# A change to a kernel

A Trainium2 kernel in raw Bass. Each change is traced through the code before it is run; then its result is given, and at the end why.

## The inputs

The reference program's inputs, by name, type and shape:

~~~text
x: float32 [8, 112, 256]
ctx_1024: float32 [8, 375, 256]
g_xattn: float32 [2]
g_ffn: float32 [2]
L0_xattn_Wq: float32 [256, 256]
L0_xattn_Wkv: float32 [256, 512]
L0_xattn_Wp: float32 [256, 256]
L0_xattn_bp: float32 [256]
L0_xattn_ln_g: float32 [16]
L0_xattn_ln_b: float32 [16]
L0_ffn_weight: float32 [256, 256]
L0_ffn_aux_weight1: float32 [256, 256]
L0_ffn_aux_weight2: float32 [256, 256]
L0_ffn_bias: float32 [256]
L1_xattn_Wq1: float32 [256, 512]
L1_xattn_Wk1: float32 [256, 512]
L1_xattn_Wv1: float32 [256, 512]
L1_xattn_Wk2: float32 [256, 512]
L1_xattn_Wv2: float32 [256, 512]
L1_xattn_Wo: float32 [512, 256]
L1_xattn_bo: float32 [256]
L1_ffn_gate_w: float32 [8, 256]
L1_ffn_gate_up_proj: float32 [8, 2048, 256]
L1_ffn_down_proj: float32 [8, 256, 1024]
~~~

## The kernel

This version passes the check below. Parts that the changes do not touch are left out, as marked.

~~~python
import itertools
import numpy as np
import concourse.bass as bass
from concourse import mybir
from contextlib import ExitStack
F = mybir.dt.float32
FR = mybir.dt.float32r
I32 = mybir.dt.int32
U32 = mybir.dt.uint32
ALU = mybir.AluOpType
ACT = mybir.ActivationFunctionType
AX = mybir.AxisListType
NB, NQ, NC, D = 8, 112, 375, 256
H0, H1 = 16, 8
NT = NB * NQ
# ... lines 16 to 21 stand in the diff
        self.entries, self.ordinal, self.total = [], {}, {}
    def put(self, stage, *i):
        self.total[stage] = self.total.get(stage, 0) + 1
        self.ordinal[(stage, *i)] = self.total[stage]
        self.entries.append((stage, *i))
    def n(self, stage, *i):
        return self.ordinal[(stage, *i)]
class Engine:
    def __init__(self, eng):
        self.eng, self.met = eng, [{}]
    def wait_ge(self, sem, value):
        if self.met[-1].get(sem.name, 0) < value:
            self.eng.wait_ge(sem, value)
            self.met[-1][sem.name] = value
# ... lines 36 to 40 left out
def f_(ap):
    return ap.bitcast(F)
# ... lines 43 to 49 left out
    if stage in ("wo", "f2"):
        return "res", i[0] % NB, 2 if stage == "f2" else 1 if i[0] < NB else 3
    if stage in ("kp", "v"):
# ... lines 53 to 91 left out
def attention_order():
# ... lines 93 to 95 left out
    def at(time, *entry):
# ... lines 97 to 105 left out
    for k, stage in enumerate(("ff0", "ff0c", "ff1", "ff1c", "ff2", "ff2c")):
        at((9.5, 11.7, 16.5, 19.7, 21.5, 24.7)[k], stage)
    for q in range(NQUAD):
        for d, stage in QUAD:
            at(TQ * q + d, stage, q)
    pair_at = [T1 + TP * p if p < NPAIR - 4 else T1 + TP * (NPAIR - 4) + TL * (p - NPAIR + 4) for p in range(NPAIR)]
    for b in range(NB):
        for d, stage, *i in PREP1 if b else FIRST1:
            at(pair_at[4 * max(b - 1, 0)] + d, stage, b, *i)
    for p, (n, f) in enumerate(PAIRED):
        last = n == 2 * NB - 1
        for d, stage in PAIR_LAST if last else PAIR:
            at(pair_at[p] + d, stage, n, f)
        if f == H1 // 2 - 1:
            for d, stage, *i in TAIL_LAST if last else TAIL1:
                at(pair_at[p] + d, stage, n if stage in ("aT", "wo") else n - NB, *i)
    at(T1 + 5, "rconst")
    for d, c in SPLIT:
        at(pair_at[NPAIR - 4] + d, "split", 0, c)
    for _, _, entry in sorted(timed):
        order.put(*entry)
    return order
def expert_order():
    order = Order()
    put = order.put
    for x in range(2):
        for c in range(3):
            put("load", x, c)
    put("pair", 0)
    put("ahead", 0)
    put("pair", 1)
    for c in range(3):
        put("load", 2, c)
    put("xin", 0)
    units = [(x, dc) for x in range(NE) for dc in range(4)]
    for i in range(len(units) + 2):
# ... lines 142 to 147 stand in the diff
                    put("pair", x + 2)
        if 1 <= i <= len(units):
            put("hid", *units[i - 1])
        if i >= 2:
            p, pdc = units[i - 2]
            put("down", p, pdc)
            if pdc == 3:
                put("sent", p)
                put("over", p)
                put("oversent", p)
                if p + 1 < NE:
                    put("ahead", p + 1)
                if p + 3 < NE:
# ... lines 161 to 168 stand in the diff
    ctx = ExitStack()
    with ctx:
        def sb(name, shape, dt=F):
            return ctx.enter_context(nc.sbuf_tensor(name, shape, dt))
        sems = {}
        def s(name):
            if name not in sems:
                sems[name] = ctx.enter_context(nc.semaphore("s_" + name))
            return sems[name]
        def overlay(size, *groups):
            made = {}
            for group in groups:
                with ExitStack() as own:
                    for name, n, dt in group:
                        made[name] = own.enter_context(nc.sbuf_tensor(name, [128, n], dt))
            sb(groups[0][0][0] + "_all", [128, size])
            return made
        ps = ctx.enter_context(nc.psum_tensor("ps", [128, 8, 512], F))
        ident = sb("ident", [128, 128])
        X = sb("X", [NQ, NB, D])
        XN = sb("XN", [NQ, NB, ROW])
        st = sb("st", [NQ, NB, 6])
        mv = sb("mv", [NQ, NB, 2])
        ve = sb("ve", [NQ, NB])
        rstd = sb("rstd", [NQ, NB])
        mhalf = sb("mhalf", [128, 48])
        gt = sb("gt", [128, 4])
        tg = sb("tg", [128, 4])
        w1n = ("Wq1", "Wk1", "Wv1", "Wk2", "Wv2")
        B = overlay(30720,
                    [("CT", 6000, F)] + [(n, 1024, F) for n in w1n] +
                    [("KT0", 1504, F), ("QA0", 448, F), ("QB0", 448, F), ("V00", 1536, F), ("ZT", 1032, F),
                     ("_0", 2776, F), ("KN0", 2048, F), ("KN1", 2048, F), ("kraw", 1024, F), ("KT1", 1504, F),
                     ("QA1", 448, F), ("QB1", 448, F), ("V01", 1536, F), ("GB", 512, F), ("_5", 1264, F), ("WO", 1024, F)],
# ... lines 203 to 214 left out
        CT, ZT = tile("CT", 128, 2, 3000), tile("ZT", 128, 4 * ROW)
# ... lines 216 to 227 left out
        WS, XGf = overlay(3584, [("WS", 3584, F)], [("XGf", 2048, FR)]).values()
        XTf, XTo = overlay(1792, [("XT", 1792, F)], [("XTo", 1536, FR)]).values()
# ... lines 230 to 234 left out
        GW = sb("GW", [128, 2, NE])
        bias = sb("bias", [NQ, 3, D])
        PF = sb("P", [128, 5120])
        P = PF[0:NQ, 0:2048].rearrange("p (a b) -> p a b", a=4)
        PT = PF[:, 2048:4736].rearrange("p (a b) -> p a b", a=6)
        PQ = PF[0:125, 1088:5120].rearrange("p (a b) -> p a b", a=3)
        nm = sb("nm", [NQ, 4])
        rsum = sb("rsum", [NQ, 4])
        rinv = sb("rinv", [NQ, 4])
        sq = sb("sq", [125, 2, 512])
        ss = sb("ss", [125, 2, 32])
        sv = sb("sv", [125, 2, 32])
        sr = sb("sr", [125, 2, 32])
        rd = sb("rd", [NQ, 16])
        ob, aw, aT = S2[:, 512:960], S2[0:NQ, 1024:1536], S2[:, 1536:1984]
        FT, FC = (S2[:, o:o + 512].rearrange("p (a b) -> p a b", a=2) for o in (2048, 2560))
        tt = sb("tt", [NQ, 2, D])
        G, Bt = (B["GB"][0:NQ, i * 256:(i + 1) * 256] for i in range(2))
        R = {n: sb("r_" + n, [NQ, NB, NE]) for n in ("p", "e1", "o1", "e2", "o2", "p2", "m", "t", "u")}
        r1 = {n: sb("q_" + n, [NQ, NB]) for n in ("mx", "z", "v1", "v2", "a", "b", "s1", "s2", "d")}
        i1, i2 = sb("i1", [NQ, NB], U32), sb("i2", [NQ, NB], U32)
        cnt = sb("cnt", [NQ, NE + 1], I32)
        dec = sb("dec", [NQ, NE])
        ebase = sb("ebase", [NQ, NE])
        base_ = sb("base", [NQ, 2, NE])
        ebi = sb("ebi", [NQ, 2, NE], I32)
# ... lines 261 to 271 stand in the diff
            return bass.IndirectOffsetOnAxis(ap=rows_i[:, x, t_:t_ + 1], axis=0)
        def scatter(e, rows, src):
            return e.indirect_dma_start(ys, rows, src, None)
# ... lines 275 to 281 left out
        YSo = PTf[:, 3072:3328]
# ... lines 283 to 314 left out
        def scores_of(n):
            return pair(n, H1 // 2)
        def first_layer_left(w, b):
# ... lines 318 to 324 stand in the diff
            return tile_.rearrange("p (h d) -> p h d", d=32)
        def tensor_attention(e, w):
            def take(*entry):
# ... lines 328 to 331 left out
            for stage, *i in order.entries:
# ... lines 333 to 387 left out
                elif stage == "S0":
# ... lines 389 to 395 left out
                    for g in range(4):
                        rows = slice(32 * g, 32 * g + 32)
# ... lines 398 to 407 left out
                elif stage == "st":
# ... lines 409 to 414 left out
                    for j, g in itertools.product(range(3), range(4)):
                        rows = slice(32 * g, 32 * g + 32)
# ... lines 417 to 502 left out
                elif stage == "S":
# ... lines 504 to 513 left out
                    for k, (qv, kv) in enumerate(((0, 0), (0, 1), (1, 0))):
                        for z in range(2):
                            rows = slice(64 * z, 64 * z + 64)
# ... lines 517 to 601 left out
                elif stage == "rt4":
                    b, = i
                    bk = take(stage, b)
                    w.wait_ge(s("rconst"), 7)
# ... lines 606 to 609 left out
        def tensor_experts(e, w):
# ... lines 611 to 617 left out
            for stage, *i in moe.entries:
                if stage == "xin":
# ... lines 620 to 624 left out
                    for t_ in range(2):
                        w.wait_ge(s(f"xg{2 * j + t_}"), 32 * (x // 2 + 1))
# ... lines 627 to 630 left out
                elif stage == "up":
                    x, dc = i
# ... lines 633 to 636 left out
                    for part in range(2):
                        for c2 in range(2):
                            for k in range(2):
                                o = k * 2048 + part * 1024 + (2 * dc + c2) * 128
                                w.wait_ge(*split_done(x, o // 1024))
# ... lines 642 to 645 left out
                elif stage == "down":
                    x, dc = i
                    u = 4 * x + dc
                    w.wait_ge(s("hid"), u + 1)
                    w.wait_ge(*split_done(x, 4 + dc // 2))
# ... lines 651 to 659 left out
                elif stage == "over":
                    x, = i
                    with e.If(count[x] > 256):
# ... lines 663 to 666 left out
                        w.wait_ge(s("xg4"), 32 * (x + 1))
# ... lines 668 to 670 left out
                elif stage == "far":
                    with e.If(count[NE] > 384):
                        w.met.append(dict(w.met[-1]))
                        for x in range(NE):
                            with e.If(count[x] > 384):
# ... lines 676 to 680 left out
                                for k in range(4):
                                    w.wait_ge(s("far_x"), 32 * (4 * x + k + 1))
# ... lines 683 to 686 left out
        def counts(e, w):
            w.wait_ge(s("cnt"), 1)
            return [e.value_load(cnt[0:1, x:x + 1], min_val=0, max_val=NT) for x in range(NE + 1)]
        def pairs_out(w, x):
            before = [pair_use[q] for q in moe.entries[:moe.entries.index(("over", x))] if q in pair_use]
            for k in range(3):
                w.wait_ge(s(f"pair{k}"), 1 + max(u // 3 for u in before if u % 3 == k))
        def sent_before(w, x, k):
            if k:
                w.wait_ge(s(f"far_y{x}"), 16 * k)
            else:
                w.wait_ge(s("tile_y"), 16 * NE)
                w.wait_ge(s("far_done"), x)
        def skipped(e, sem, before, by):
            with e.Else():
                if before:
                    e.wait_ge(sem, before)
                e.sem_inc(sem, by)
        def tensor_tile(e, w, W, k):
            pe, act, dve = s("tile_pe"), s("tile_act"), s("tile_dve")
# ... lines 707 to 729 left out
        def vector_start(e, w):
# ... lines 731 to 734 left out
            e.memset(ZT, 0.0).then_inc(s("dve0"), 1)
            e.memset(ps[:, 2:4, :], 0.0).then_inc(s("dve0"), 1)
            centre_weights(e, w, Wkv, "in_Wkv", PS_SET)
        def centre_weights(e, w, W, what, at):
            w.wait_ge(s(what), 16)
            for k in range(2):
                h = W[:, k, 0:256].rearrange("p (h d) -> p h d", d=16)
                e.tensor_reduce(S2[:, 0:16], h, AX.X, ALU.add).then_inc(s("dve0"), 1)
                w.wait_ge(s("dve0"), at + 1)
                e.tensor_scalar(S2[:, 16:32], S2[:, 0:16], 1.0 / 16, None, ALU.mult).then_inc(s("dve0"), 1)
                w.wait_ge(s("dve0"), at + 2)
                e.tensor_tensor(h, h, S2[:, 16:32].unsqueeze(2).to_broadcast([128, 16, 16]),
                                ALU.subtract).then_inc(s("dve0"), 1)
                at += 3
            w.wait_ge(s("dve0"), at)
        def vector_attention(e, w):
            for stage, *i in order.entries:
                if stage == "stats0":
                    b, = i
                    w.wait_ge(s("in_x" if b >= 2 else "in_x0"), 16)
                    e.bn_stats(st[:, b, :], X[:, b, :]).then_inc(s("stats0"), 1)
# ... lines 756 to 759 left out
                elif stage == "gain":
                    w.wait_ge(s("in_g"), 16)
                    w.wait_ge(s("in_bt"), 16)
                    e.scalar_tensor_tensor(Bt, G, 4.0, Bt, ALU.mult, ALU.mult).then_inc(s("dve0"), 1)
                    w.wait_ge(s("dve0"), Q_SET + 1)
                    e.scalar_tensor_tensor(G, G, 4.0, G, ALU.mult, ALU.mult).then_inc(s("dve0"), 1)
                elif stage == "stats":
# ... lines 767 to 769 left out
                    e.bn_stats(st[:, b, :], X[:, b, :]).then_inc(s("stats"), 1)
                    w.wait_ge(s("stats"), k - 1)
                    e.bn_aggr(mv[:, b, :], st[:, b, :]).then_inc(s("stats"), 1)
                elif stage == "norm":
# ... lines 774 to 778 left out
                    e.tensor_scalar(XN[:, b, 0:D], X[:, b, :], mv[:, b, 0:1], rstd[:, b:b + 1], ALU.subtract,
                                    ALU.mult).then_inc(s("norm"), 1)
                elif stage == "kss":
# ... lines 782 to 786 left out
                    e.tensor_reduce(ss[:, p, :], sq[:, p, :].rearrange("p (h d) -> p h d", d=16), AX.X,
                                    ALU.add).then_inc(s("kss"), 1)
                elif stage == "ksc":
# ... lines 790 to 798 left out
                    e.tensor_tensor(out_, kraw[:, p, :].rearrange("p (h d) -> p h d", d=16),
                                    sr[:, p, :].unsqueeze(2).to_broadcast([125, 32, 16]), ALU.mult).then_inc(s("ksc"), 1)
# ... lines 801 to 808 left out
                elif stage == "k1c":
# ... lines 810 to 815 left out
                    e.tensor_tensor(KK[buf][:, 2 * f + 1, 0:487], ps[:, bk, 0:487], f_(KK[buf][:, 2 * f, 0:487]),
                                    ALU.subtract).then_inc(bank_sem("k1", b, f), 1)
                elif stage == "q1c":
# ... lines 819 to 821 left out
                    e.scalar_tensor_tensor(QL[buf][:, 1, :, :], ps[:, bk, 0:448].rearrange("p (f n) -> p f n", f=4),
                                           0.125, f_(QL[buf][:, 0, :, :]), ALU.mult,
                                           ALU.subtract).then_inc(bank_sem("q1", b), 1)
# ... lines 825 to 848 left out
                elif stage == "aw":
# ... lines 850 to 856 left out
                    e.tensor_tensor(aw[:, 0:256].rearrange("p (h d) -> p h d", d=16), pv[:, :, 0:16],
                                    rd[:, :].unsqueeze(2).to_broadcast([NQ, 16, 16]),
                                    ALU.mult).then_inc(bank_sem("obT", b), 1)
                elif stage == "res":
                    b, r = i
                    src = ("f2", b) if r == 2 else ("wo", b if r == 1 else NB + b)
                    bi, gi = ((0, 0), (1, 2), (2, 1))[r - 1]
                    w.wait_ge(s(f"in_b{bi}"), 16)
                    w.wait_ge(s(src[0]), o_(*src))
                    e.tensor_tensor(tt[:, b % 2, :], ps[0:NQ, bank(*src), 0:256], bias[:, bi, :],
                                    ALU.add).then_inc(bank_sem(*src), 1)
                    if r != 2:
                        w.wait_ge(s("act0"), 1)
                        for sem_, v in emptied(src):
                            w.wait_ge(sem_, v)
                        e.scalar_tensor_tensor(X[:, b, :], tt[:, b % 2, :], tg[0:NQ, gi:gi + 1], X[:, b, :],
                                               ALU.mult, ALU.add).then_inc(s("radd"), 1)
                elif stage == "radd":
                    b, = i
# ... lines 876 to 882 stand in the diff
        radd_order = [(x[1], x[2] if x[0] == "res" else 2) for x in order.entries
                      if x[0] == "radd" or x[0] == "res" and x[2] != 2]
        def radd_value(b, r):
            return radd_order.index((b, r)) + 1
        def keys_copy(e, w, b, j):
# ... lines 888 to 892 left out
            src = ps[:, bank("spk", b, j), 0:500].rearrange("p (g n) -> p g n", g=4)
            if j == 2:
                t = e.activation(dst, src, ACT.Copy)
            else:
                t = e.tensor_copy(dst, src)
            t.then_inc(bank_sem("spk", b, j), 1)
        def pt_copy(e, w, n, f, z):
# ... lines 900 to 906 left out
            dst, src = PT[0:125, 2 * (p % 3) + z, 0:wd], ps[0:125, 2 + z, 0:wd]
            if z == 0:
                e.activation(dst, src, ACT.Copy).then_inc(s("pt_act"), 1)
            else:
                e.tensor_copy(dst, src).then_inc(s("pt_dve"), 1)
        def vector_route(e, w, stage, b):
# ... lines 913 to 915 left out
            if stage == "rt1":
                bk = bank("rt0", b)
                w.wait_ge(s("rt0"), b + 1)
                e.tensor_reduce(q["mx"], ps[0:NQ, bk, 0:8], AX.X, ALU.max).then_inc(s("rmax"), 1)
                w.wait_ge(s("rmax"), b + 1)
                e.tensor_scalar(r["t"], ps[0:NQ, bk, 0:8], q["mx"], None, ALU.subtract).then_inc(bank_sem("rt0", b), 1)
            elif stage == "rt2":
                w.wait_ge(s("rexp"), b + 1)
                e.tensor_reduce(q["z"], r["u"], AX.X, ALU.add).then_inc(s("rchain"), 1)
# ... lines 925 to 927 left out
                e.tensor_scalar(r["p"], r["u"], q["d"], None, ALU.mult).then_inc(s("rchain"), 1)
                w.wait_ge(s("rconst"), 4)
                first_of(e, w, c + 3, r["p"], q["v1"], r["e1"], q["a"], r["o1"])
                w.wait_ge(s("rchain"), c + 7)
                e.scalar_tensor_tensor(r["p2"], r["o1"], -2.0, r["p"], ALU.mult, ALU.add).then_inc(s("rchain"), 1)
            elif stage == "rt3":
                first_of(e, w, c + 8, r["p2"], q["v2"], r["e2"], q["b"], r["o2"])
                w.wait_ge(s("rchain"), c + 12)
                e.tensor_tensor(r["m"], r["o1"], r["o2"], ALU.add).then_inc(s("rchain"), 1)
            elif stage == "rt4":
                e.tensor_tensor(q["s1"], q["v1"], q["v2"], ALU.add).then_inc(s("rchain"), 1)
# ... lines 939 to 941 left out
                for to, v in ((XN, "v1"), (XN2, "v2")):
                    e.scalar_tensor_tensor(to[:, b, D:D + 1], q[v], q["s2"], tg[0:NQ, 3:4], ALU.mult,
                                           ALU.mult).then_inc(s("rchain"), 1)
            else:
                k, j, bk = b % 2, 1 - b % 2, bank("rt4", b)
                w.wait_ge(s("rt4"), b + 1)
                if b == 0:
                    w.wait_ge(s("rconst"), 5)
# ... lines 950 to 952 left out
                e.tensor_tensor(r["u"], ps[0:NQ, bk, 0:8], base_[:, k, :], ALU.add).then_inc(s("rchain"), 1)
                e.tensor_tensor(base_[:, j, :], ps[0:NQ, bk, 8:16], base_[:, k, :],
                                ALU.add).then_inc(bank_sem("rt4", b), 1)
                at = c + 18
                for oh, s_, i_ in ((r["o1"], q["a"], i1), (r["o2"], q["b"], i2)):
                    w.wait_ge(s("rchain"), at)
                    e.tensor_tensor(r["t"], r["u"], oh, ALU.mult).then_inc(s("rchain"), 1)
                    w.wait_ge(s("rchain"), at + 1)
                    e.tensor_reduce(s_, r["t"], AX.X, ALU.add).then_inc(s("rchain"), 1)
                    w.wait_ge(s("rchain"), at + 2)
                    e.tensor_copy(i_[:, b:b + 1], s_).then_inc(s("rchain"), 1)
                    at += 3
        def first_of(e, w, at, src, v, eq, mx, oh):
            w.wait_ge(s("rchain"), at)
            e.tensor_reduce(v, src, AX.X, ALU.max).then_inc(s("rchain"), 1)
            w.wait_ge(s("rchain"), at + 1)
            e.scalar_tensor_tensor(eq, src, v, dec[:, :], ALU.is_equal, ALU.mult).then_inc(s("rchain"), 1)
            w.wait_ge(s("rchain"), at + 2)
            e.tensor_reduce(mx, eq, AX.X, ALU.max).then_inc(s("rchain"), 1)
            w.wait_ge(s("rchain"), at + 3)
            e.tensor_scalar(oh, eq, mx, None, ALU.is_equal).then_inc(s("rchain"), 1)
        def vector_experts(e, w):
# ... lines 975 to 977 left out
            e.tensor_tensor(R["t"][:, 0, :], base_[:, 0, :], ebase[:, :], ALU.subtract).then_inc(s("cnt0"), 1)
            w.wait_ge(s("cnt0"), 1)
            e.tensor_copy(cnt[:, 0:NE], R["t"][:, 0, :]).then_inc(s("cnt0"), 1)
            e.tensor_reduce(r1["d"][:, 0:1], R["t"][:, 0, :], AX.X, ALU.max).then_inc(s("cnt0"), 1)
            w.wait_ge(s("cnt0"), 3)
            e.tensor_copy(cnt[:, NE:NE + 1], r1["d"][:, 0:1]).then_inc(s("cnt"), 1)
# ... lines 984 to 992 stand in the diff
                    w.wait_ge(s("xina"), x + 1)
                    e.tensor_tensor(XGT[:, j, 1, :], ps[:, PAIRS[u % 3][0], :], f_(XGT[:, j, 0, :]),
                                    ALU.subtract).then_inc(s(f"pair{u % 3}"), 1)
                elif stage == "up":
                    x, dc = i
                    u, n = pair_use[(stage, x, dc)], 4 * x + dc
                    w.wait_ge(s("up"), n + 1)
                    w.wait_ge(s("silu"), n + 1)
                    e.tensor_tensor(H32[:, n % 2, :], SG[:, n % 2, :], ps[:, PAIRS[u % 3][1], :],
# ... lines 1002 to 1012 stand in the diff
                elif stage == "down" and i[1] == 3:
                    x, k = i[0], 2 * (i[0] % 2)
                    w.wait_ge(s("down"), 2 * (4 * x + 3) + 1)
                    if x >= 2:
                        w.wait_ge(s(f"y{k}"), 16 * (x // 2))
                    e.tensor_scalar(YS[:, k, :], ps[:, 5, 0:256], weight(x, 0), None, ALU.mult).then_inc(s("yc0"), 1)
                elif stage == "over":
                    x, = i
                    with e.If(count[x] > 256):
                        w.met.append(dict(w.met[-1]))
# ... lines 1023 to 1028 stand in the diff
                        for x in range(NE):
                            with e.If(count[x] > 384):
                                w.met.append(dict(w.met[-1]))
                                for c in range(6):
                                    cs = slice(c * 1024, (c + 1) * 1024)
                                    w.wait_ge(s("far_wh"), 6 * x + c + 1)
# ... lines 1035 to 1060 stand in the diff
            e.tensor_tensor(XGTo[:, 1, :], ps[:, 5, 0:256], f_(XGTo[:, 0, :]), ALU.subtract).then_inc(dve, 1)
            for q in range(2):
                w.wait_ge(pe, 6 * k + 2 + q)
                w.wait_ge(act, 6 * k + 2 + q)
                e.tensor_tensor(HS[:, q * 512:(q + 1) * 512], SG[:, q, :], ps[:, 2 * q + 1, :], ALU.mult).then_inc(dve, 1)
            for q, bk in ((0, 4), (1, 7)):
                o = slice(q * 512, (q + 1) * 512)
                w.wait_ge(act, 6 * k + 4 + q)
                e.tensor_tensor(HTo[1][:, o], ps[:, bk, :], f_(HTo[0][:, o]), ALU.subtract).then_inc(dve, 1)
        def split_low(e, w, x, c):
# ... lines 1071 to 1083 stand in the diff
            e.dma_start(G, A["lng16"].partition_broadcast(NQ)).then_inc(s("in_g"), 16)
            e.dma_start(Bt, A["lnb16"].partition_broadcast(NQ)).then_inc(s("in_bt"), 16)
            e.dma_start(gt[:, 0:2], A["g_xattn"].partition_broadcast(128)).then_inc(s("in_gx"), 16)
# ... lines 1087 to 1090 left out
        def scalar_attention(e, w):
            for stage, *i in order.entries:
                if stage == "xtc":
                    b, r = i
                    w.wait_ge(s("xt"), o_("xt", b, r))
                    e.activation(XT[:, :, b * NQ:(b + 1) * NQ],
# ... lines 1097 to 1103 stand in the diff
                    w.wait_ge(s("kp"), o_("kq", b, p))
                    w.wait_ge(s("dve0"), PS_SET)
                    if b:
# ... lines 1107 to 1143 left out
                elif stage in ("ff0c", "ff1c", "ff2c"):
                    src = stage[:3]
                    dst = {"ff0": FT, "ff1": FC, "ff2": FW[0]}[src]
                    w.wait_ge(s(src), 1)
                    w.wait_ge(s("dve0"), Q_SET)
                    e.activation(dst, ps[:, bank(src), :].rearrange("p (a b) -> p a b", a=2),
                                 ACT.Copy).then_inc(bank_sem(src), 1)
# ... lines 1151 to 1159 left out
                elif stage == "q1c":
                    b, = i
                    n, buf, bk = NB + b, b % 2, bank("q1", b)
                    w.wait_ge(s("q1"), b + 1)
                    if b >= 2:
# ... lines 1165 to 1171 stand in the diff
                    b, j = i
                    n, rows = NB + b, NQ if j == 0 else 125
                    w.wait_ge(s("v1"), o_("v1", b, j))
# ... lines 1175 to 1178 left out
                    e.activation(VV[b % 2][0:rows, j, :], ps[0:rows, bank("v1", b, j), :],
# ... lines 1180 to 1220 left out
        def scalar_experts(e, w):
# ... lines 1222 to 1226 left out
            for stage, *i in moe.entries:
# ... lines 1228 to 1237 left out
                elif stage == "up":
                    x, dc = i
# ... lines 1240 to 1257 left out
                elif stage == "over":
                    x, = i
                    with e.If(count[x] > 256):
                        w.met.append(dict(w.met[-1]))
                        pairs_out(w, x)
                        if x:
                            w.wait_ge(s("tile_y"), 16 * x)
                        scalar_tile(e, w, x, x)
                        w.met.pop()
                    skipped(e, s("tile_act"), 6 * x, 6)
                elif stage == "far":
                    with e.If(count[NE] > 384):
                        w.met.append(dict(w.met[-1]))
                        for x in range(NE):
# ... lines 1272 to 1282 left out
                            with e.Else():
                                e.wait_ge(s("tile_act"), 6 * (NE + 4 * x))
                                e.sem_inc(s("tile_act"), 24)
                                if x:
                                    e.wait_ge(s("far_wh"), 6 * x)
                                e.sem_inc(s("far_wh"), 6)
                        w.met.pop()
        def scalar_tile(e, w, k, x):
# ... lines 1291 to 1300 left out
            e.activation(YSo, ps[:, 6, 0:256], ACT.Copy, scale=weight(x, 2)).then_inc(act, 1)
# ... lines 1302 to 1307 left out
        def pool_start(e, w):
            e.memset(ident[:, :], 0.0).then_inc(s("pool0"), 1)
            w.wait_ge(s("pool0"), 1)
            e.affine_select(out=ident[:, :], in_=ident[:, :], compare_op=ALU.not_equal, fill=1.0, base=0,
                            pattern=[[-1, 128]], channel_multiplier=1).then_inc(s("pool0"), 1)
            e.memset(mhalf[:, :], -0.5).then_inc(s("pool0"), 1)
            e.memset(YSo, 0.0).then_inc(s("pool0"), 1)
# ... lines 1315 to 1321 left out
        def pool_attention(e, w):
            for stage, *i in order.entries:
                if stage == "rs0":
                    bs = slice(1, NB) if i[0] else slice(0, 1)
                    w.wait_ge(s("stats0"), 2 * bs.stop)
                    e.tensor_scalar(ve[:, bs], mv[:, bs, 1], EPS, None, ALU.add).then_inc(s("rstd0"), 1)
                    w.wait_ge(s("rstd0"), 2 * i[0] + 1)
                    e.tensor_tensor(rstd[:, bs], ve[:, bs], mhalf[0:NQ, bs], ALU.pow).then_inc(s("rstd0"), 1)
                elif stage == "stats":
# ... lines 1331 to 1333 left out
                    e.tensor_scalar(ve[:, b:b + 1], mv[:, b, 1:2], EPS, None, ALU.add).then_inc(s("rstd"), 1)
# ... lines 1335 to 1337 left out
                elif stage == "kss":
# ... lines 1339 to 1342 left out
                    e.tensor_scalar(sv[:, p, :], ss[:, p, :], 1.0 / 16, EPS, ALU.mult, ALU.add).then_inc(s("sr"), 1)
# ... lines 1344 to 1347 left out
                elif stage == "qaff":
# ... lines 1349 to 1354 left out
                    e.tensor_tensor(qn[:, :, 0:16], qn[:, :, 0:16], g, ALU.mult).then_inc(s("qaff"), 1)
                    w.wait_ge(s("qaff"), 3 * b + 2)
                    e.tensor_tensor(qn[:, :, 0:16], qn[:, :, 0:16], be, ALU.add).then_inc(s("qaff"), 1)
                elif stage == "rconst":
                    e.iota(ebi[:, 0, :], pattern=[[NT, NE]], base=0, channel_multiplier=0).then_inc(s("rconst"), 1)
                    e.iota(ebi[:, 1, :], pattern=[[-1, NE]], base=NE, channel_multiplier=0).then_inc(s("rconst"), 1)
                    w.wait_ge(s("rconst"), 1)
                    e.tensor_copy(ebase[:, :], ebi[:, 0, :]).then_inc(s("rconst"), 1)
                    w.wait_ge(s("rconst"), 2)
                    e.tensor_copy(dec[:, :], ebi[:, 1, :]).then_inc(s("rconst"), 1)
                    w.wait_ge(s("rconst"), 3)
                    e.tensor_copy(base_[:, 0, :], ebase[:, :]).then_inc(s("rconst"), 1)
                    w.wait_ge(s("ksc"), order.total["ksc"])
                    e.memset(ones[:, :], 1.0).then_inc(s("rconst"), 1)
                    w.wait_ge(s("rconst"), 6)
                    e.affine_select(out=tri[:, :], in_=ones[:, :], compare_op=ALU.is_ge, fill=0.0, base=-1,
                                    pattern=[[1, NQ]], channel_multiplier=-1).then_inc(s("rconst"), 1)
# ... lines 1372 to 1384 stand in the diff
                    for z in range(2):
# ... lines 1386 to 1409 stand in the diff
                        scatter(e, result_rows(x, t_), YS[:, k, :]).then_inc(s(f"y{k}"), 16)
                elif stage == "oversent":
                    x, = i
                    w.wait_ge(s("tile_act"), 6 * (x + 1))
                    scatter(e, result_rows(x, 2), YSo).then_inc(s("tile_y"), 16)
                elif stage == "far":
                    count = counts(e, w)
                    with e.If(count[NE] > 384):
                        w.met.append(dict(w.met[-1]))
# ... lines 1419 to 1433 stand in the diff
            def pk(name):
                return A[name].rearrange("(k p) n -> p k n", p=128)
            e.dma_start(Wkv[:, :, :], pk("L0_xattn_Wkv")).then_inc(s("in_Wkv"), 16)
            e.dma_start(X[:, 0:2, :], A["x"][0:2].rearrange("b p d -> p b d")).then_inc(s("in_x0"), 16)
# ... lines 1438 to 1440 left out
            e.dma_start(X[:, 2:NB, :], A["x"][2:NB].rearrange("b p d -> p b d")).then_inc(s("in_x"), 16)
# ... lines 1442 to 1450 left out
            e.dma_start(GW[:, :, :], pk("gate_wT")).then_inc(s("in_GW"), 16)
        def sync_attention(e, w):
            w.wait_ge(s("dve0"), ZT_SET)
# ... lines 1454 to 1460 stand in the diff
                    x, c = i
                    w.wait_ge(s("v1"), order.total["v1"])
                    if x == 1:
# ... lines 1464 to 1471 left out
                    src = A["dwnT"][x] if c == 2 else A["gupT"][x, :, c * 2048:(c + 1) * 2048]
                    e.dma_start(WR[x % 3][:, c * 2048:(c + 1) * 2048], src).then_inc(s(f"wg{x % 3}{c}"), 16)
                elif stage == "pair":
                    x, = i
                    w.wait_ge(s("scatter"), 32 * NB)
                    for t_ in range(2):
# ... lines 1478 to 1480 left out
                        row = x * NT + t_ * 128
                        e.dma_start(XG[:, k, :], xs[row:row + 128, 0:D]).then_inc(s(f"xg{k}"), 16)
                        e.dma_start(EX[:, x, t_, :], xs[row:row + 128, D:ROW]).then_inc(s(f"xg{k}"), 16)
                elif stage == "ahead":
                    x, = i
                    if x >= 1:
                        w.wait_ge(s("xg4"), 32 * x)
                        w.wait_ge(s("tile_pe"), 6 * (x - 1) + 1)
                    row = x * NT + 256
                    e.dma_start(XG[:, 4, :], xs[row:row + 128, 0:D]).then_inc(s("xg4"), 16)
# ... lines 1491 to 1496 stand in the diff
                        for x in range(NE):
                            with e.If(count[x] > 384):
                                w.met.append(dict(w.met[-1]))
                                w.wait_ge(s("down"), 8 * NE)
                                w.wait_ge(s("xg4"), 32 * NE)
                                w.wait_ge(s("tile_pe"), 6 * NE)
                                sent_before(w, x, 0)
                                for c in range(3):
                                    src = A["dwnT"][x] if c == 2 else A["gupT"][x, :, c * 2048:(c + 1) * 2048]
                                    e.dma_start(WR[0][:, c * 2048:(c + 1) * 2048], src).then_inc(s("far_w"), 16)
                                for k in range(4):
                                    row = x * NT + 384 + 128 * k
                                    sent_before(w, x, k)
                                    e.dma_start(XG[:, 4, :], xs[row:row + 128, 0:D]).then_inc(s("far_x"), 16)
                                    e.dma_start(EX[:, x, 2, :], xs[row:row + 128, D:ROW]).then_inc(s("far_x"), 16)
                                w.met.pop()
                            with e.Else():
                                if x:
                                    e.wait_ge(s("far_x"), 128 * x)
                                    e.wait_ge(s("far_w"), 48 * x)
# ... lines 1517 to 1532 stand in the diff
        @block.sync
        def _(e):
            w = Engine(e)
# ... lines 1536 to 1585 left out
~~~

## The check

Each version is built for the chip and then run in the instruction-level simulator with its race detector on. The run must end, and the outputs must be finite and agree with the reference within bounds. A version can fail by a data race, a semaphore race, a deadlock, NaN or inf, wrong values, a read of memory that it has not written, or a refusal by the build. The simulator fills memory that was never written with NaN and refuses most reads of bytes that still belong to an earlier tile. The race detector takes semaphore waits and drains, with what follows from them, as order. Queue order serves between TensorE's matmuls and transposes, except in the row-tile case below; on another engine it does not order a compute instruction's write after an earlier compute instruction's read, whatever the distance. It also counts as data races, when nothing orders them, two engines on one PSUM bank and 32-partition quadrant, reads included; two matmuls from different row tiles of one tiling mode into one bank and quadrant; and two Pool instructions in which different Q7 cores both read or both write the same 16 partitions, the cores being counted from each operand's start partition. A wait on an engine's compute instruction covers its earlier compute instructions. Most reads of SBUF or PSUM bytes last written under another tensor's name are refused, padding included.

## Change 1, to the kernel above

~~~diff
--- before.py
+++ after.py
@@ -16,6 +16,7 @@
 NE, NI = 8, 1024
 KT1 = [(0, 112), (112, 125), (237, 125), (362, 125)]
 EPS = 1e-5
+LAST, FAR, ZERO_ROWS = 2 * NT, 3 * NT, 4608
 ROW = D + 2
 class Order:
     def __init__(self):
@@ -142,6 +143,8 @@
         if i < len(units):
             x, dc = units[i]
             put("up", x, dc)
+            if dc == 0 and x:
+                put("split", x, 5)
             if dc == 2 and x + 1 < NE:
                 put("xin", x + 1)
                 if x + 2 < NE:
@@ -161,8 +164,9 @@
                     for c in range(3):
                         put("load", p + 3, c)
         if i < len(units) and dc >= 1 and x + 1 < NE:
-            put("split", x + 1, 2 * dc - 2)
-            put("split", x + 1, 2 * dc - 1)
+            for c in ((0, 1), (2,), (3, 4))[dc - 1]:
+                put("split", x + 1, c)
+    put("sum")
     put("far")
     return order
 def build(nc, A, out):
@@ -261,11 +265,14 @@
         tri, ones = sq[0:NQ, 0, 0:NQ], sq[0:NQ, 1, 0:NQ]
         XN2 = B["_2"][0:NQ, 0:NB * ROW].rearrange("p (a b) -> p a b", a=NB)
         EX = sb("EX", [128, NE, 3, 2])
-        own, own_i, rows_f, rows_i = (sb(n, [128, NE, 3], d) for n, d in
-                                      (("own", F), ("own_i", I32), ("rows_f", F), ("rows_i", I32)))
+        own, rows_e, rows_f, rows_g, own_i, rows_i = (sb(n, [128, NE, 3], I32 if n[-1] == "i" else F) for n in
+                                              ("own", "rows_e", "rows_f", "rows_g", "own_i", "rows_i"))
+        choice_i = sb("choice_i", [NQ, 2, NB], I32)
+        own_far, token = sb("own_far", [128, NE]), sb("token", [128, 2, 3])
         Y2 = B["WR2"][0:NQ, 0:NB * 512].rearrange("p (b c d) -> p b c d", b=NB, c=2)
+        Y7 = B["WR2"][0:NQ, NB * 512:NB * 768].rearrange("p (b d) -> p b d", b=NB)
         xs = nc.dram_tensor("xs", [NE * NT, ROW], F).ap()
-        ys = nc.dram_tensor("ys", [2 * NT + NE * 3 * 128 + 1, D], F).ap()
+        ys = nc.dram_tensor("ys", [ZERO_ROWS + NE * 3 * 128, D], F).ap()
         def weight(x, t_):
             return EX[:, x, t_, 0:1]
         def result_rows(x, t_):
@@ -318,7 +325,7 @@
             w.wait_ge(s("st"), 4 * (NB - 1 + b))
             w.wait_ge(s("av0"), 4 * (NB - 1 + b))
         def split_done(x, c):
-            return s("wl_pool" if c % 2 else "wl_dve"), 3 * x + c // 2 + 1
+            return s("wl"), 6 * x + c + 1
         ONES_SET, PS_SET, ZT_SET, KV_SET, Q_SET, G_SET = 2, 5, 4, 11, 17, 19
         ID_SET, MH_SET, V0_SET, KN1_SET = 2, 3, 8, 10
         def heads(tile_):
@@ -876,7 +883,7 @@
                     w.wait_ge(s("rtanh"), b + 1)
                     e.scalar_tensor_tensor(X[:, b, :], tt[:, b % 2, :], tg[0:NQ, 2:3], X[:, b, :],
                                            ALU.mult, ALU.add).then_inc(s("radd"), 1)
-                elif stage == "split" and i[1] % 2 == 0:
+                elif stage == "split":
                     split_low(e, w, *i)
                 elif stage in ("rt1", "rt2", "rt3", "rt4", "rt5"):
                     vector_route(e, w, stage, *i)
@@ -984,9 +991,7 @@
             count = counts(e, w)
             for stage, *i in moe.entries:
                 if stage == "split":
-                    x, c = i
-                    if c % 2 == 0:
-                        split_low(e, w, x, c)
+                    split_low(e, w, *i)
                 elif stage == "xin":
                     x, = i
                     u, j = pair_use[(stage, x)], x % 2
@@ -1002,11 +1007,6 @@
                                     ALU.mult).then_inc(s(f"pair{u % 3}"), 1)
                 elif stage == "hid":
                     x, n = i[0], 4 * i[0] + i[1]
-                    if i[1] == 1:
-                        for k in (2 * (x % 2), 2 * (x % 2) + 1):
-                            w.wait_ge(s(f"xg{k}"), 32 * (x // 2 + 1))
-                        w.wait_ge(s("xg4"), 32 * (x + 1))
-                        rows_of(e, w, x, slice(0, 3), 2 * x)
                     w.wait_ge(s("hhi"), n + 1)
                     e.tensor_tensor(HT[:, n % 3, 1, :], H32[:, n % 2, :], f_(HT[:, n % 3, 0, :]),
                                     ALU.subtract).then_inc(s("hid"), 1)
@@ -1023,6 +1023,8 @@
                         vector_tile(e, w, x)
                         w.met.pop()
                     skipped(e, s("tile_dve"), 5 * x, 5)
+                elif stage == "sum":
+                    add_by_choice(e, w, "in_y", "comb")
                 elif stage == "far":
                     with e.If(count[NE] > 384):
                         w.met.append(dict(w.met[-1]))
@@ -1035,26 +1037,16 @@
                                     e.tensor_tensor(WL[0][:, cs], WR[0][:, cs], f_(WH[0][:, cs]),
                                                     ALU.subtract).then_inc(s("far_wl"), 1)
                                 for k in range(4):
-                                    w.wait_ge(s("far_x"), 32 * (4 * x + k + 1))
-                                    rows_of(e, w, x, slice(2, 3), 2 * (NE + 4 * x + k))
                                     vector_tile(e, w, NE + 4 * x + k)
                                 w.met.pop()
                             with e.Else():
-                                e.wait_ge(s("rows"), 2 * (NE + 4 * x))
-                                e.sem_inc(s("rows"), 8)
                                 e.wait_ge(s("tile_dve"), 5 * (NE + 4 * x))
                                 e.sem_inc(s("tile_dve"), 20)
                                 if x:
                                     e.wait_ge(s("far_wl"), 6 * x)
                                 e.sem_inc(s("far_wl"), 6)
+                        add_by_choice(e, w, "far_in", "comb_far")
                         w.met.pop()
-        def rows_of(e, w, x, t, at):
-            given = EX[:, x, t, 1].bitcast(I32)
-            w.wait_ge(s("rconst"), 11)
-            e.scalar_tensor_tensor(rows_f[:, x, t], given, 0.0, own[:, x, t], ALU.is_equal,
-                                   ALU.mult).then_inc(s("rows"), 1)
-            w.wait_ge(s("rows"), at + 1)
-            e.tensor_tensor(rows_i[:, x, t], rows_f[:, x, t], given, ALU.add).then_inc(s("rows"), 1)
         def vector_tile(e, w, k):
             pe, act, dve = s("tile_pe"), s("tile_act"), s("tile_dve")
             w.wait_ge(act, 6 * k + 1)
@@ -1071,13 +1063,19 @@
             cs = slice(c * 1024, (c + 1) * 1024)
             w.wait_ge(s("wh"), 6 * x + c + 1)
             e.tensor_tensor(WL[x % 3][:, cs], WR[x % 3][:, cs], f_(WH[x % 2][:, cs]),
-                            ALU.subtract).then_inc(split_done(x, c)[0], 1)
+                            ALU.subtract).then_inc(s("wl"), 1)
+        def add_by_choice(e, w, sem, done):
+            w.wait_ge(s(sem), 16 * NB)
+            for c in range(2):
+                for b in range(NB):
+                    if c:
+                        w.wait_ge(s(done), b + 1)
+                    e.tensor_tensor(X[:, b, :], X[:, b, :], Y2[:, b, c, :], ALU.add).then_inc(s(done), 1)
+            w.wait_ge(s(done), 2 * NB)
         def vector_combine(e, w):
             for b in range(NB):
-                w.wait_ge(s(f"in_y{b}"), 16)
-                for c in range(2):
-                    w.wait_ge(s("comb"), 2 * b + c)
-                    e.tensor_tensor(X[:, b, :], X[:, b, :], Y2[:, b, c, :], ALU.add).then_inc(s("comb"), 1)
+                w.wait_ge(s(f"in_l{b}"), 16)
+                e.tensor_tensor(X[:, b, :], X[:, b, :], Y7[:, b, :], ALU.add).then_inc(s("last"), 1)
         def scalar_start(e, w):
             e.dma_start(CT[:, :, 0:375], A["ctxT"].rearrange("(k p) n -> p k n", p=128)[:, :, 0:375]).then_inc(s("in_ct0"), 16)
             e.dma_start(Wq0[:, :, :], A["L0_xattn_Wq"].rearrange("(k p) n -> p k n", p=128)).then_inc(s("in_Wq"), 16)
@@ -1097,7 +1095,7 @@
                                  ps[:, bank("xt", b, r), 0:2 * NQ].rearrange("p (k n) -> p k n", k=2),
                                  ACT.Copy).then_inc(bank_sem("xt", b, r), 1)
                     if r == 3:
-                        w.wait_ge(s("rconst"), 9)
+                        w.wait_ge(s("rconst"), 10)
                         e.activation(XN2[:, b, 0:D], XN[:, b, 0:D], ACT.Copy).then_inc(s("xn2"), 1)
                 elif stage == "kq":
                     b, p = i
@@ -1165,7 +1163,7 @@
                         w.wait_ge(s("scores"), scores_of(n - 2))
                     else:
                         first_layer_left(w, b)
-                        w.wait_ge(s("zero_xs"), 16 * 14)
+                        w.wait_ge(s("zero"), 16 * (14 + ZERO_ROWS // 512))
                     e.activation(QL[buf][:, 0, :, :], ps[:, bk, 0:448].rearrange("p (f n) -> p f n", f=4), ACT.Copy,
                                  scale=0.125).then_inc(s("q1a"), 1)
                 elif stage == "v1c":
@@ -1372,13 +1370,19 @@
                     w.wait_ge(s("qt2"), NQUAD)
                     w.wait_ge(s("spk"), order.total["spk"])
                     w.wait_ge(s("spq"), NB)
+                    e.iota(choice_i[:, :, :], pattern=[[NT, 2], [NQ, NB]], base=1,
+                           channel_multiplier=1).then_inc(s("rconst"), 1)
+                    w.wait_ge(s("rconst"), 8)
                     for k, to in enumerate((XN, XN2)):
-                        e.iota(to[:, :, D + 1:ROW].bitcast(I32), pattern=[[NQ, NB], [0, 1]], base=1 + k * NT,
-                               channel_multiplier=1).then_inc(s("rconst"), 1)
-                    e.iota(own_i[:, :, :], pattern=[[384, NE], [128, 3]], base=1 + 2 * NT,
+                        e.tensor_copy(to[:, :, D + 1:ROW], choice_i[:, k, :]).then_inc(s("rconst"), 1)
+                    e.iota(own_i[:, 0:NE - 1, :], pattern=[[384, NE - 1], [128, 3]], base=ZERO_ROWS,
                            channel_multiplier=1).then_inc(s("rconst"), 1)
-                    w.wait_ge(s("rconst"), 10)
+                    e.iota(own_i[:, NE - 1, :], pattern=[[128, 3]], base=ZERO_ROWS + 384 * (NE - 1) - LAST,
+                           channel_multiplier=1).then_inc(s("rconst"), 1)
+                    w.wait_ge(s("rconst"), 12)
                     e.tensor_copy(own[:, :, :], own_i[:, :, :]).then_inc(s("rconst"), 1)
+                    w.wait_ge(s("rconst"), 13)
+                    e.tensor_scalar(own_far[:, :], own[:, :, 2], -float(FAR), None, ALU.add).then_inc(s("rconst"), 1)
                 elif stage == "sc":
                     p = pair(*i)
                     w.wait_ge(s("rinv"), p + 1)
@@ -1386,24 +1390,41 @@
                         k = 2 * (p % 2) + z
                         e.tensor_scalar(P[:, k, 0:487], P[:, k, 0:487], rinv[:, k:k + 1], None,
                                         ALU.mult).then_inc(s("psc"), 1)
-                elif stage == "split" and i[1] % 2:
-                    split_low(e, w, *i)
                 elif stage == "rt5":
                     b, = i
                     w.wait_ge(s("norm"), o_("norm", b, 3))
-                    w.wait_ge(s("zero_xs"), 16 * 14)
+                    w.wait_ge(s("zero"), 16 * (14 + ZERO_ROWS // 512))
                     w.wait_ge(s("xn2"), b + 1)
                     for z, (i_, rows) in enumerate(((i1, XN), (i2, XN2))):
                         w.wait_ge(s("rchain"), 24 * b + 21 + 3 * z)
                         e.indirect_dma_start(xs, bass.IndirectOffsetOnAxis(ap=i_[:, b:b + 1], axis=0), rows[:, b, :],
                                              None).then_inc(s("scatter"), 16)
+        def rows_of(e, w, x):
+            given, n = EX[:, x, :, 1], 4 * x
+            for k in (2 * (x % 2), 2 * (x % 2) + 1):
+                w.wait_ge(s(f"xg{k}"), 32 * (x // 2 + 1))
+            w.wait_ge(s("xg4"), 32 * (x + 1))
+            w.wait_ge(s("rconst"), 14)
+            if x == NE - 1:
+                e.tensor_scalar(token[:, 0, :], given, float(NT), -float(NT), ALU.is_gt, ALU.mult).then_inc(s("rows"), 1)
+                w.wait_ge(s("rows"), n + 1)
+                e.tensor_tensor(token[:, 1, :], token[:, 0, :], given, ALU.add).then_inc(s("rows"), 1)
+                w.wait_ge(s("rows"), n + 2)
+                given, n = token[:, 1, :], n + 2
+            e.tensor_scalar(rows_e[:, x, :], given, 0.0, None, ALU.is_equal).then_inc(s("rows"), 1)
+            w.wait_ge(s("rows"), n + 1)
+            e.tensor_tensor(rows_f[:, x, :], rows_e[:, x, :], own[:, x, :], ALU.mult).then_inc(s("rows"), 1)
+            w.wait_ge(s("rows"), n + 2)
+            e.tensor_tensor(rows_g[:, x, :], rows_f[:, x, :], given, ALU.add).then_inc(s("rows"), 1)
+            w.wait_ge(s("rows"), n + 3)
+            e.tensor_scalar(rows_i[:, x, :], rows_g[:, x, :], float(LAST if x == NE - 1 else 0), None,
+                            ALU.add).then_inc(s("rows"), 1)
+            w.wait_ge(s("rows"), n + 4)
         def pool_experts(e, w):
             for stage, *i in moe.entries:
-                if stage == "split" and i[1] % 2:
-                    split_low(e, w, *i)
-                elif stage == "sent":
+                if stage == "sent":
                     x, = i
-                    w.wait_ge(s("rows"), 2 * x + 2)
+                    rows_of(e, w, x)
                     for t_ in range(2):
                         k = 2 * (x % 2) + t_
                         w.wait_ge(s(f"yc{t_}"), x + 1)
@@ -1419,15 +1440,31 @@
                         for x in range(NE):
                             with e.If(count[x] > 384):
                                 w.met.append(dict(w.met[-1]))
+                                given = EX[:, x, 2:3, 1]
                                 for k in range(4):
-                                    n = NE + 4 * x + k
-                                    w.wait_ge(s("rows"), 2 * (n + 1))
-                                    w.wait_ge(s("tile_act"), 6 * (n + 1))
+                                    n = 4 * x + k
+                                    w.wait_ge(s("far_x"), 32 * (n + 1))
+                                    e.tensor_scalar(rows_e[:, x, 2:3], given, 0.0, None,
+                                                    ALU.is_equal).then_inc(s("far_rows"), 1)
+                                    w.wait_ge(s("far_rows"), 4 * n + 1)
+                                    e.tensor_tensor(rows_f[:, x, 2:3], rows_e[:, x, 2:3], own_far[:, x:x + 1],
+                                                    ALU.mult).then_inc(s("far_rows"), 1)
+                                    w.wait_ge(s("far_rows"), 4 * n + 2)
+                                    e.tensor_tensor(rows_g[:, x, 2:3], rows_f[:, x, 2:3], given,
+                                                    ALU.add).then_inc(s("far_rows"), 1)
+                                    w.wait_ge(s("far_rows"), 4 * n + 3)
+                                    e.tensor_scalar(rows_i[:, x, 2:3], rows_g[:, x, 2:3], float(FAR), None,
+                                                    ALU.add).then_inc(s("far_rows"), 1)
+                                    w.wait_ge(s("far_rows"), 4 * n + 4)
+                                    w.wait_ge(s("tile_act"), 6 * (NE + n + 1))
                                     scatter(e, result_rows(x, 2), YSo).then_inc(s(f"far_y{x}"), 16)
                                 w.wait_ge(s(f"far_y{x}"), 64)
                                 e.sem_inc(s("far_done"), 1)
                                 w.met.pop()
                             with e.Else():
+                                if x:
+                                    e.wait_ge(s("far_rows"), 16 * x)
+                                e.sem_inc(s("far_rows"), 16)
                                 e.sem_inc(s("far_done"), 1)
                         w.met.pop()
         def sync_start(e, w):
@@ -1454,7 +1491,10 @@
             w.wait_ge(s("sc0"), 8)
             dz = xs.rearrange("(p r) d -> p (r d)", p=128)
             for k in range(14):
-                e.dma_start(dz[:, k * 4 * ROW:(k + 1) * 4 * ROW], ZT).then_inc(s("zero_xs"), 16)
+                e.dma_start(dz[:, k * 4 * ROW:(k + 1) * 4 * ROW], ZT).then_inc(s("zero"), 16)
+            for k in range(ZERO_ROWS // 512):
+                e.dma_start(ys[512 * k:512 * (k + 1), :].rearrange("(p r) d -> p (r d)", p=128),
+                            ZT[:, 0:4 * D]).then_inc(s("zero"), 16)
         def sync_experts(e, w):
             for stage, *i in moe.entries:
                 if stage == "load":
@@ -1491,6 +1531,11 @@
                     e.dma_start(EX[:, x, 2, :], xs[row:row + 128, D:ROW]).then_inc(s("xg4"), 16)
                 elif stage == "over" and i[0] == 0:
                     count = counts(e, w)
+                elif stage == "sum":
+                    for k in range(4):
+                        w.wait_ge(s(f"y{k}"), 16 * ((NE - k // 2) // 2))
+                    w.wait_ge(s("tile_y"), 16 * (NE - 1))
+                    by_choice(e, 1, "in_y")
                 elif stage == "far":
                     with e.If(count[NE] > 384):
                         w.met.append(dict(w.met[-1]))
@@ -1517,16 +1562,21 @@
                                 e.sem_inc(s("far_x"), 128)
                                 e.sem_inc(s("far_w"), 48)
                         w.wait_ge(s("far_done"), NE)
+                        w.wait_ge(s("comb"), 2 * NB)
+                        by_choice(e, 1 + FAR, "far_in")
                         w.met.pop()
+        def by_choice(e, at, sem):
+            for b in range(NB):
+                src = ys[at:at + 2 * NT, :].rearrange("(c t) d -> t c d", c=2)[b * NQ:(b + 1) * NQ]
+                e.dma_start(Y2[:, b, :, :], src).then_inc(s(sem), 16)
         def sync_combine(e, w):
             for k in range(4):
                 w.wait_ge(s(f"y{k}"), 16 * (NE // 2))
             w.wait_ge(s("tile_y"), 16 * NE)
             for b in range(NB):
-                src = ys[1:1 + 2 * NT, :].rearrange("(c t) d -> t c d", c=2)[b * NQ:(b + 1) * NQ]
-                e.dma_start(Y2[:, b, :, :], src).then_inc(s(f"in_y{b}"), 16)
+                e.dma_start(Y7[:, b, :], ys[1 + LAST + b * NQ:1 + LAST + (b + 1) * NQ, :]).then_inc(s(f"in_l{b}"), 16)
             for b in range(NB):
-                w.wait_ge(s("comb"), 2 * (b + 1))
+                w.wait_ge(s("last"), b + 1)
                 e.dma_start(out[b, :, :], X[:, b, :]).then_inc(s("out"), 16)
             w.wait_ge(s("out"), 16 * NB)
         block = ctx.enter_context(nc.Block())
~~~

### Trace

1. The diff in order.
- Constants: LAST=1792, FAR=2688, ZERO_ROWS=4608 (NT=896).
- `expert_order`: chunk 5 of each split moves behind `up(x,0)`. "sum" is put before "far".
- Buffers: `rows_e`, `rows_g`, `choice_i`, `own_far`, `token`; Y7 in WR2 columns 4096..6143; ys is 7680 rows.
- `split_done`: one semaphore "wl", value 6x+c+1. Vector takes all splits.
- Vector: `rows_of` removed with its xg and xg4 waits; `add_by_choice` added; `vector_combine` reads Y7.
- Scalar: rconst wait 9 becomes 10; "zero_xs" becomes "zero" at 16*23.
- Pool: new iotas and copies; `rows_of` inside "sent"; far rows counted on "far_rows".
- Sync: nine zero DMAs into ys; a "sum" stage with waits on y0..y3 and tile_y 16*7; `by_choice`; a combine of the last region.

2. Are the ys regions disjoint? Experts 0..6 write rows 1..1792. Expert 7 subtracts 896 from second-choice tokens and adds 1792, so it writes rows 1793..2688. Far rows are 2689..4480. Padding rows run from 4608 to 4608+2688+256+127=7679, inside 7680. For x=7 with given 0, own holds 4608+2688-1792 and LAST restores it. In far, x=7 padding lands at 2688+4608+2688+256-1792-2688=5760 upward, which is junk never read and is written only after `tile_y` reached 16*NE. The numbers hold; all are below 2^24, so fp32 keeps them exact.

3. Is everything read from ys written first? Zeroing covers 512*9=4608 rows; each source is `ZT[:, 0:1024]` of 1032 columns. Scatter rt5 waits "zero" at 368, which is the full 14+9 DMAs, and ys scatters follow on Pool. Closed by `w.wait_ge(s("zero"), 16 * (14 + ZERO_ROWS // 512))`.

4. rconst counts: ebi 1,2; ebase 3; dec 4; base 5; ones 6; tri 7; choice_i 8; copies 9,10; own_i 11,12; own 13; own_far 14. Scalar's 10 covers both column copies, and rt5 gets that through xn2. `choice_i` gives 1+p+112b+896k, the former value, now as a float. The copy pairs `to[:, :, D + 1:ROW]` ([112,8,1]) with `choice_i[:, k, :]` ([112,8]): equal element counts, different ranks. The Trainium skill does not say how a builder treats that, so it stays a small risk.

5. rows counts on Pool: n=4x, four increments; x=7 starts at 28, token takes 29 and 30, then 31..34. Each read has its wait. The scatter reads `rows_i` after n+4. Float `is_equal` against 0.0 picks padding, since xs is zeroed and tokens start at 1.

6. Removed waits: Vector still reads `weight(x, 0)` in "down". Does it still follow the EX DMA? TensorE waits `xg{2 * j + t_}` at 32*(x//2+1) in "xin"; Vector waits "down" at 8x+7, which TensorE signals later. The chain closes it. `weight(x, 2)` on ScalarE follows TensorE's xg4 wait likewise.

7. Far on Pool: for k=1, `rows_i[:, x, 2:3]` is overwritten while scatter k=0 may be reading it? Pool waits far_x 32*(n+1), and sync issues that load only after `sent_before` sees far_y at 16*k. Ordered. The Else adds 16 to far_rows after waiting 16x, matching four tiles of four.

8. Splits: entries for x+1 are 0; 1; 2; 3,4 in order, and 5 after `up(x+1,0)`. The need is at `down` with dc=2, later in Vector's order, so no cycle is visible. SPLIT for x=0 and the load waits in lines 1464-1471 are left out.

9. Y2 over WR2: experts 2 and 5 use that slot. Sync at "sum" waits y0 at 64, so expert 6 is down, long after expert 5's splits. Y7 ends at 6144, the slot's width. Far weights use WR[0].

10. The "sum" waits. y0,y1: (8-0)//2=4, 64, all the increments. y2,y3: 7//2=3, 48, with expert 7's scatter still to come. Can it mix with expert 5's? Vector waits `s(f"y{k}"), 16 * (x // 2)` = 48 before writing YS slot 2 for x=7, and Pool scatters after yc0, so y2 is ordered. The yc1 side is in left-out ScalarE lines.

11. tile_y: sync waits `16 * (NE - 1)` = 112. Scatter 6 takes it from 96 to 112 and scatter 7 from 112 to 128. Is scatter 7 issued only after scatter 6 has landed? Pool's "oversent" has only `w.wait_ge(s("tile_act"), 6 * (x + 1))`. ScalarE waits `s("tile_y"), 16 * x`, but inside `with e.If(count[x] > 256)`. Its Else, `skipped(e, s("tile_act"), 6 * x, 6)`, waits tile_act 42 and adds 6, never looking at tile_y. The mean load is 1792/8=224, so a skipped expert 7 is the usual case.

12. Does something else order them? Between the two scatters Pool does `rows_of(7)`, waits yc0, yc1 at 8, scatters YS, then waits tile_act 48. None of the printed waits derives from scatter 6's completion. Sync's `ahead(7)` waits xg4 and tile_pe only. The shared Pool queue gives no order: the Trainium skill, on why a DMA increments by 16, says two DMAs in flight on one semaphore can fill each other's count, because SDMA engines finish independently. Thus 112 can be met by, say, 12 increments of scatter 6 and 4 of scatter 7, with expert 6's rows unread-safe when `by_choice` reads ys.

13. Did the earlier code have such an intermediate wait? Its tile_y waits are at 16*x before scatter x is issued, and at 16*NE, the total. The 112 wait beside a possible scatter 7 is new. The other new totals (in_y 128, far_in 128, zero 368) are full counts, and in_l is one semaphore per b.

14. Weighing: the address arithmetic, Pool counts and overlays close. The fault found is the tile_y wait at 112, which increments of two unordered DMAs can meet whenever expert 7 has at most 256 rows. With more than 256 the ScalarE wait orders them and the version would pass. The rank mismatch in the copy is a lesser build risk. The forecast is a semaphore race on tile_y.

Verdict before the run: it fails with a semaphore race (chance of passing: 36 in 100).

### Result

The version failed with a semaphore race.

~~~text
SemaphoreRace: Pool (I-1188) increments semaphore 151:s_tile_y from 112 to 128 and is not ordered after SP (I-294)'s wait for it >= 112, which can be met by Pool (I-1161) (incremented it to 112) and also by this update: on hardware the wait may pass after either.
~~~

## Trying a fix

Steps 11 and 12 found this fault: Pool I-1188 is expert 7's `YSo` scatter, I-1161 expert 6's, SP I-294 the `16 * (NE - 1)` = 112 wait in "sum". The repair must order the last scatter after the increments up to 112 on every branch; "oversent" does that.

~~~diff
--- before.py
+++ after.py
@@ -1433,4 +1433,5 @@
                     x, = i
                     w.wait_ge(s("tile_act"), 6 * (x + 1))
+                    w.wait_ge(s("tile_y"), 16 * x)
                     scatter(e, result_rows(x, 2), YSo).then_inc(s("tile_y"), 16)
                 elif stage == "far":
~~~

Pool now meets `tile_y` at 16 * x before it issues scatter x, so the step from 112 to 128 follows every increment that SP counted. Each wait needs only scatters that Pool issued earlier, so no cycle arises, and for x = 0 the helper emits none. The same pattern holds for `y2` through Vector's wait at 48; `y3` likely has its match in left-out ScalarE lines. A hidden fault in the later combine is the main remaining risk, a modest one. Chance of passing: 84 in 100.

The patched version passed the check.

The run confirms that the new wait clears the race and brings no deadlock in the simulator; the patched version was not run on a chip. The patch cures the fault but orders more than SP's wait needs: experts 1 to 6 wait too, so Pool gives up having two `YSo` scatters in flight. A wait for expert 7 alone, or a semaphore of its own, would also do. The try's "must" is thus too strict: ordering the last scatter after SP's wait would be safe as well. That `y3` has its match rests on left-out ScalarE lines.

## Why change 1 failed

An increment that a wait did not count is safe when it is ordered after the wait, or after the increments that the wait counted. The Trainium skill's DMA page gives the reason: two DMAs in flight on one semaphore can fill each other's count.

Before the change SP waited for the total, `16 * NE`, and ScalarE's waits on a taken branch preceded the scatter of the same expert. A chip could be harmed: SP could read ys before scatter 6 has fully landed, and expert 6's overflow rows, if it has any, could come back stale.

The trace in hindsight. Steps 11 to 13 decided it, and they hold: the wait for 112, the Else branch that skips `tile_y`, and a count that was no longer the total. The sums of step 2 recount: expert 7's padding ends at 4608+2688+256+127=7679, and its far padding starts at 5760. Step 8 lists the splits in the right order but groups them wrongly: chunks 0 and 1 go together at `dc` 1, chunk 2 at `dc` 2, and chunks 3 and 4 at `dc` 3. Its conclusion does not change. Step 4's doubt about the copy of unequal rank is settled for build and simulator, since the patched version keeps the copy and passes. Steps 8 and 10 left the SPLIT table, the load waits and the `yc1` side to lines left out; the pass covers them in the simulator only.

To carry over. For each wait for less than the total of a semaphore, check that every increment which the wait does not count is ordered after the wait, or after the increments that it counts, on the skipped branch of each conditional too.
